# A change to a kernel

A Trainium2 kernel in raw Bass. Each change is traced through the code before it is run; then its result is given, and at the end why.

## The inputs

From the reference program:

~~~python
kernel_name = 'mk_gps_d4_gnn_r16_d9aa47'
~~~

The reference program's inputs, by name, type and shape:

~~~text
x: float32 [3125, 256]
src: int32 [100000]
dst: int32 [100000]
edge_attr_2: float32 [100000, 2]
L0_gnn_Wq: float32 [256, 256]
L0_gnn_Wk: float32 [256, 256]
L0_gnn_Wv: float32 [256, 256]
L0_gnn_Wo_w: float32 [256, 256]
L0_gnn_Wo_b: float32 [256]
L0_gnn_ln1_g: float32 [256]
L0_gnn_ln1_b: float32 [256]
L0_gnn_ln2_g: float32 [256]
L0_gnn_ln2_b: float32 [256]
L0_gnn_ffn_w1: float32 [256, 512]
L0_gnn_ffn_b1: float32 [512]
L0_gnn_ffn_w2: float32 [512, 256]
L0_gnn_ffn_b2: float32 [256]
L0_mix_wq: float32 [256, 256]
L0_mix_wk: float32 [256, 256]
L0_mix_wv: float32 [256, 256]
L0_mix_wo: float32 [256, 256]
L0_mix_bo: float32 [256]
L0_mix_ln_k_g: float32 [64]
L0_mix_ln_k_b: float32 [64]
L0_mix_ln_v_g: float32 [64]
L0_mix_ln_v_b: float32 [64]
L0_ffn_W_gat: float32 [256, 16]
L0_ffn_att_src: float32 [4, 4]
L0_ffn_att_dst: float32 [4, 4]
L0_ffn_b_gat: float32 [16]
L0_ffn_ln_gamma: float32 [16]
L0_ffn_ln_beta: float32 [16]
L0_ffn_W1: float32 [4, 256, 512]
L0_ffn_b1: float32 [4, 512]
L0_ffn_W2: float32 [4, 512, 256]
L0_ffn_b2: float32 [4, 256]
L0_ffn_edge_index: int32 [2, 65536]
L1_gnn_W: float32 [256, 256]
L1_gnn_b: float32 [256]
L1_mix_Wq: float32 [256, 256]
L1_mix_Wk: float32 [256, 256]
L1_mix_Wv: float32 [256, 256]
L1_mix_Wm: float32 [256, 256]
L1_mix_W1: float32 [512, 512]
L1_mix_W2: float32 [512, 256]
L1_mix_g1: float32 [256]
L1_mix_b1: float32 [256]
L1_mix_g2: float32 [256]
L1_mix_b2: float32 [256]
L1_ffn_sW1: float32 [256, 256]
L1_ffn_sb1: float32 [256]
L1_ffn_sW2: float32 [256, 128]
L1_ffn_sb2: float32 [128]
L1_ffn_sW3: float32 [128, 256]
L1_ffn_sb3: float32 [256]
L1_ffn_eW1: float32 [4, 256, 128]
L1_ffn_eb1: float32 [4, 128]
L1_ffn_eW2: float32 [4, 128, 64]
L1_ffn_eb2: float32 [4, 64]
L1_ffn_eW3: float32 [4, 64, 256]
L1_ffn_eb3: float32 [4, 256]
L1_ffn_gW: float32 [256, 4]
L1_ffn_gb: float32 [4]
L2_gnn_W_forward: float32 [64, 256]
L2_gnn_W_reverse: float32 [64, 256]
L2_gnn_attn_forward: float32 [1, 4, 64]
L2_mix_w_qkv: float32 [256, 768]
L2_mix_b_qkv: float32 [768]
L2_mix_norm_g: float32 [256]
L2_mix_norm_b: float32 [256]
L2_mix_w_fc1: float32 [256, 768]
L2_mix_b_fc1: float32 [768]
L2_mix_w_fc2: float32 [768, 256]
L2_mix_b_fc2: float32 [256]
L2_ffn_Wr: float32 [256, 8]
L2_ffn_br: float32 [8]
L2_ffn_ln_g: float32 [8, 256]
L2_ffn_ln_b: float32 [8, 256]
L2_ffn_W1: float32 [8, 256, 1024]
L2_ffn_b1: float32 [8, 1024]
L2_ffn_W2: float32 [8, 1024, 256]
L2_ffn_b2: float32 [8, 256]
L3_gnn_Wq: float32 [256, 256]
L3_gnn_bq: float32 [256]
L3_gnn_Wk: float32 [256, 256]
L3_gnn_bk: float32 [256]
L3_gnn_Wv: float32 [256, 256]
L3_gnn_bv: float32 [256]
L3_gnn_Wo: float32 [256, 256]
L3_gnn_bo: float32 [256]
L3_gnn_W1: float32 [256, 512]
L3_gnn_b1: float32 [512]
L3_gnn_W2: float32 [512, 256]
L3_gnn_b2: float32 [256]
L3_gnn_bn1_g: float32 [256]
L3_gnn_bn1_b: float32 [256]
L3_gnn_bn2_g: float32 [256]
L3_gnn_bn2_b: float32 [256]
L3_mix_t: float32 [4]
L3_mix_w_qkv: float32 [256, 384]
L3_mix_mem_kv: float32 [2, 4, 32, 4]
L3_mix_w_out: float32 [128, 256]
L3_mix_b_out: float32 [256]
L3_mix_g_out: float32 [256]
L3_mix_g_pre: float32 [256]
L3_ffn_attention_mask: float32 [8, 1, 1, 256]
L3_ffn_wr: float32 [256, 1]
L3_ffn_br: float32 [1]
L3_ffn_w1: float32 [256, 1024]
L3_ffn_b1: float32 [1024]
L3_ffn_w2: float32 [1024, 256]
L3_ffn_b2: float32 [256]
~~~

## The kernel

This version passes the check below. Parts that the changes do not touch are left out, as marked.

~~~python
from contextlib import ExitStack
import concourse.bass as bass
from concourse import mybir
F32 = mybir.dt.float32
BF16 = mybir.dt.bfloat16
I32 = mybir.dt.int32
ALU = mybir.AluOpType
ACT = mybir.ActivationFunctionType
AX = mybir.AxisListType
N = 3125
NP = 125
T = N // NP
D = 256
FAR = 1e30
class Scope:
# ... lines 16 to 33 left out
    def sb(self, n, shape, dtype=F32):
        return self.stack.enter_context(self.nc.sbuf_tensor(f"{self.name}_{n}", shape, dtype))
    def ps(self, n, shape, dtype=F32):
        return self.stack.enter_context(self.nc.psum_tensor(f"{self.name}_{n}", shape, dtype))
# ... lines 38 to 65 left out
STREAMS = 8
def edge_list(nc, k, name, G, J):
    def kept(n, shape):
        return nc.dram_tensor(f"{name}_{n}", shape, F32, kind="Internal").ap()
    room = G * NP * SLOTS
    return dict(G=G, J=J, room=room, starts=k.sb(f"{name}_starts", [128, T]), slots=kept("slots", (room + 128 * J, 4)),
                keys=kept("keys", (J, 128)), tiles=kept("tiles", (J, 128)), nodes=kept("nodes", (1, G * NP + 2)),
                fresh=kept("fresh", (G, NP)), ending=kept("ending", (G, NP)), first=kept("first", (1, G)))
def sort_edges(nc, edge, src, dst, attr, E, const, name, beside, inv_deg=None, clear=None):
    J, G, room = edge["J"], edge["G"], edge["room"]
# ... lines 76 to 78 left out
    with Scope(nc, name) as k:
        sb, sem = k.sb, k.sem
# ... lines 81 to 83 left out
        totals, wide = sb("totals", [T, STREAMS, 128]), sb("wide", [T, 128])
# ... lines 85 to 92 left out
            at = j.sb("at", [128, J, 2]) if attr is not None else None
# ... lines 94 to 193 left out
        with Scope(nc, name + "2") as j:
            hot_ready, counted = j.sem("hot_ready"), j.sem("counted")
            summed, based, degrees, rooted, rooting = (j.sem(n) for n in ("summed", "based", "degrees", "rooted", "rooting"))
            total, need, need_i, incl = j.sb("total", [T, 128]), j.sb("need", [T, 128]), j.sb("need_i", [T, 128], I32), j.sb("incl", [T, 128])
            excl, ones, base = j.sb("excl", [T, 128]), j.sb("ones", [T, 128]), j.sb("base", [T, 1])
            base_ps, starts_ps, deg_ps = (j.ps(n, [128, 512]) for n in ("base_ps", "starts_ps", "deg_ps"))
            with nc.Block() as block:
# ... lines 201 to 241 left out
                def _(pe):
# ... lines 243 to 250 left out
                    if inv_deg is not None:
                        pe.transpose(deg_ps[0:NP, 0:T], total[:, 0:NP], const["eye"][0:T, 0:T]).then_inc(degrees, 1)
# ... lines 253 to 257 left out
        with Scope(nc, name + "3") as j:
            hot_tT = j.sb("hot_tT", [T, 2, STREAMS * 128])
            key_row, tile_row = j.sb("key_row", [128, 3, STREAMS, 128]), j.sb("tile_row", [T, 3, STREAMS * 128])
            table = j.sb("table", [T, 2, STREAMS, 128])
# ... lines 262 to 268 left out
            with nc.Block() as block:
# ... lines 270 to 285 left out
                def _(act):
                    for i in range(GROUPS):
# ... lines 288 to 290 left out
                        act.copy(table[:, i % 2, :, :], S_ps[0:T, :, :]).then_inc(copied, 1)
# ... lines 292 to 330 left out
                            ins = dve.scalar_tensor_tensor(out=same[:, u, :], in0=key_row[:, i % 3, u, :], scalar=key[:, c:c + 1], in1=const["before"][:, :], op0=ALU.is_equal, op1=ALU.mult, accum_out=rank[:, n, u:u + 1])
# ... lines 332 to 337 left out
                def _(pool):
                    for i in range(GROUPS):
                        pool.wait_ge(placed, i + 1)
                        pool.nop(nofuse=True)
                        for u in range(STREAMS):
                            c = i * STREAMS + u
                            pool.indirect_dma_start(edge["slots"], bass.IndirectOffsetOnAxis(ap=where[:, c:c + 1], axis=0), load[:, c, :], None).then_inc(scattered, 16)
                    pool.wait_ge(scattered, 16 * J)
def row_tiles(k, edge, name):
    G = edge["G"]
# ... lines 348 to 350 left out
def edge_rows(nc, edge, const, name):
    G = edge["G"]
    data = edge["data"]
    count = G * NP
    with Scope(nc, name) as j:
        at_i, at = j.sb("at_i", [128, G], I32), j.sb("at", [128, G])
# ... lines 357 to 364 left out
        with nc.Block() as block:
# ... lines 366 to 394 left out
            def _(dve):
# ... lines 396 to 415 left out
                dve.tensor_copy(nodeT[0:G, :], t_ps[0:G, 0:NP]).then_inc(flat_ready, 1)
                dve.wait_ge(around, 32)
                dve.tensor_tensor(fresh[0:G, :], nodeT[0:G, :], prev[0:G, :], ALU.not_equal)
                dve.tensor_tensor(lastT[0:G, :], nodeT[0:G, :], nxt[0:G, :], ALU.not_equal).then_inc(lasts, 1)
                dve.drain()
                dve.tensor_scalar(ending[0:G, :], lastT[0:G, :], -FAR, None, ALU.mult)
                dve.tensor_scalar(fresh[0:G, :], fresh[0:G, :], -FAR, None, ALU.mult)
                dve.drain().then_inc(masks, 1)
                dve.wait_ge(across, 2)
# ... lines 425 to 431 stand in the diff
    WA = W + (H if tops else 0)
# ... lines 433 to 439 stand in the diff
        sb, ps, sem = k.sb, k.ps, k.sem
        own_rows = sb("rows", [128, ring, SLOTS, row_width])
        rows = [own_rows[:, n, :, :] for n in range(ring)] + list(more)
        hot = sb("hot", [128, HOTS, 2 * NP])
        hotT = sb("hotT", [128, 2, 2, 128]) if QW else None
        term = sb("term", [128, SLOTS, H])
        raised = sb("raised", [128, SLOTS, H])
        row_top = sb("row_top", [128, H])
        top = lent_top if lent_top is not None else sb("top", [128, 16, H])
# ... lines 449 to 466 stand in the diff
        masks = [sem(f"masks{n}") for n in range(2)]
        (hot_ready, turned, turned_sb, own_ready, own_used, topped, below_ready, weighed, message_ready, slot_summed, part_kept,
         flipped, scanned, flat_back, spread_ready, gap_ready, factor_ready, lowered, scaled, totalled, added) = (sem(n) for n in (
             "hot_ready", "turned", "turned_sb", "own_ready", "own_used", "topped", "below_ready", "weighed", "message_ready", "slot_summed", "part_kept",
             "flipped", "scanned", "flat_back", "spread_ready", "gap_ready", "factor_ready", "lowered", "scaled", "totalled", "added"))
        def values(g):
            if kind == "dot":
                return rows[g % RING][0:NP, :, D:2 * D]
            if kind == "add":
                return rows[g % RING][0:NP, :, 0:VW]
            return message[0:NP, g % 2, :, :]
# ... lines 478 to 483 stand in the diff
        with nc.Block() as block:
            @block.gpsimd
            def _(pool):
                for g in range(G):
                    n = g % RING
                    for s in range(SLOTS):
                        if g >= RING:
# ... lines 491 to 497 stand in the diff
            @block.sync
            def _(sp):
                if beside is not None:
                    beside.sync(sp)
                for b in range(BLOCKS):
                    n, m = b % 2, size[b] * NP
                    if b >= 2:
                        sp.wait_ge(scanned, b - 1)
                    for to, of in ((fresh, "fresh"), (ending, "ending")):
                        sp.dma_start(to[0:H, n, 0:m], along(edge[of][b * BLOCK:b * BLOCK + size[b], :].rearrange("g p -> (g p)"), H)).then_inc(masks[n], 16)
                    if inner is not None:
                        inner.sync(sp, (b - 1) * BLOCK, b * BLOCK)
                if inner is not None:
                    inner.sync(sp, (BLOCKS - 1) * BLOCK, G + 8)
                    inner.sync_end(sp)
            @block.tensor
            def _(pe):
                def turn(g):
                    pe.wait_ge(hot_ready, g + 1)
                    if g >= 2:
                        pe.wait_ge(turned_sb, g - 1)
                    for q in range(2):
                        ins = pe.transpose(turn_ps(g)[:, q, :], hot[0:NP, g % HOTS, q * NP:(q + 1) * NP], const["eye"][0:NP, 0:NP])
                    ins.then_inc(turned, 1)
                def own(g):
                    t = pe.value_load(ids[0:1, g:g + 1], min_val=0, max_val=T - 1)
                    pe.wait_ge(turned_sb, g + 1)
                    if g >= 2:
                        pe.wait_ge(own_used, g - 1)
                    for q in range(2):
                        ins = pe.matmul(own_ps[g % 2][0:NP, 0:QW], hotT[0:NP, g % 2, q, 0:NP], per_target[0:NP, bass.ds(t + q, 1), :].rearrange("p a w -> p (a w)"), start=(q == 0), stop=(q == 1))
                    ins.then_inc(own_ready, 1)
                def sum_slots(g):
                    pe.wait_ge(message_ready, g + 1)
                    if g >= 2:
                        pe.wait_ge(part_kept, g - 1)
                    if QW and g + 4 < G:
                        pe.wait_ge(turned_sb, g + 5)
                    for s in range(SLOTS):
                        ins = pe.matmul(part_ps(g), const["eye"][0:NP, 0:NP], values(g)[:, s, :], start=(s == 0), stop=(s == SLOTS - 1))
                    ins.then_inc(slot_summed, 1)
# ... lines 539 to 545 stand in the diff
                        g = b * BLOCK + q
                        ins = pe.transpose(topT_ps[0:H, q * NP:(q + 1) * NP], top[0:NP, g % 16, :], const["eye"][0:NP, 0:NP])
# ... lines 548 to 572 stand in the diff
                    if QW and 0 <= i + 3 < G:
                        own(i + 3)
                    if beside is not None:
                        beside.tensor(pe, i)
                    if inner is not None:
                        inner.tensor(pe, i)
            @block.scalar
            def _(act):
                def one_hot(g):
                    if g >= HOTS:
                        act.wait_ge(totalled, g - HOTS + 1)
                    act.activation(hot[0:NP, g % HOTS, :], const["ramp"][0:NP, 0:2 * NP], ACT.Abs, scale=-1.0, bias=edge["rel"][0:NP, g:g + 1])
                    act.drain()
# ... lines 586 to 592 stand in the diff
                    act.copy(hotT[0:NP, g % 2, :, 0:NP], turn_ps(g)).then_inc(turned_sb, 1)
                def weigh(g):
                    act.wait_ge(below_ready, g + 1)
                    if g:
                        act.wait_ge(message_ready, g)
                    act.activation(weight[0:NP, :, :], below[0:NP, g % 2, :, :], ACT.Exp).then_inc(weighed, 1)
                def keep(g):
                    act.wait_ge(slot_summed, g + 1)
                    if QW and g + 6 < G:
                        act.wait_ge(turned, g + 7)
                    if g >= PARTS:
                        act.wait_ge(totalled, g - PARTS + 1)
                    act.copy(part[0:NP, g % PARTS, 0:W].rearrange("p (h v) -> p h v", h=H)[:, :, 0:dv], part_ps(g).rearrange("p (h v) -> p h v", h=H)).then_inc(part_kept, 1)
                def factors(b):
# ... lines 607 to 627 stand in the diff
                    if beside is not None:
                        beside.scalar(act, i)
                    if inner is not None:
                        inner.scalar(act, i)
            @block.vector
            def _(dve):
                def score(g):
                    r, n = rows[g % RING], g % 2
                    dve.wait_ge(gathered[g % RING], 16 * SLOTS * (g // RING + 1))
                    if kind == "dot":
                        dve.wait_ge(own_ready, g + 1)
                        dve.tensor_tensor(r[0:NP, :, 0:D], r[0:NP, :, 0:D], own_ps[g % 2][0:NP, 0:D].unsqueeze(1).to_broadcast([NP, SLOTS, D]), ALU.mult).then_inc(own_used, 1)
# ... lines 640 to 644 left out
                    else:
                        if kind == "add":
                            dve.wait_ge(own_ready, g + 1)
                            dve.tensor_tensor(term[0:NP, :, :], r[0:NP, :, VW:VW + H], own_ps[g % 2][0:NP, 0:H].unsqueeze(1).to_broadcast([NP, SLOTS, H]), ALU.add).then_inc(own_used, 1)
# ... lines 649 to 667 left out
                def send(g):
                    n, r = g % 2, rows[g % RING]
                    dve.wait_ge(weighed, g + 1)
                    w = weight[0:NP, :, :]
                    if kind == "mix":
                        if g >= 2:
                            dve.wait_ge(slot_summed, g - 1)
                        for h in range(H):
                            ins = dve.tensor_tensor(message[0:NP, n, :, h * dv:(h + 1) * dv], r[0:NP, :, 0:dv], w[:, :, h:h + 1].to_broadcast([NP, SLOTS, dv]), ALU.mult)
                    else:
                        v = values(g).rearrange("p s (h v) -> p s h v", h=H)
# ... lines 679 to 684 stand in the diff
                    dve.wait_ge(flipped, b + 1)
                    dve.wait_ge(masks[n], 32 * (b // 2 + 1))
                    carry = low[0:H, :] if b == 0 else held[0:H, 1 - n:2 - n]
                    dve.tensor_tensor_scan(upto[0:H, 0:m], fresh[0:H, n, 0:m], topT_ps[0:H, 0:m], carry, ALU.add, ALU.max)
                    dve.drain()
                    dve.tensor_copy(held[0:H, n:n + 1], upto[0:H, m - 1:m])
                    if b:
                        dve.wait_ge(flat_back, b)
                    dve.tensor_tensor_scan(whole[0:H, 0:m][:, ::-1], ending[0:H, n, 0:m][:, ::-1], upto[0:H, 0:m][:, ::-1], -FAR, ALU.add, ALU.max).then_inc(scanned, 1)
# ... lines 694 to 698 left out
                def fall_behind(b):
# ... lines 700 to 703 left out
                    mine = top[0:NP, g % 16:g % 16 + size[b], :]
                    dve.tensor_tensor(gap[0:NP, 0:size[b], :], mine, back_ps[0:NP, 0:size[b] * H].rearrange("p (q h) -> p q h", h=H), ALU.subtract).then_inc(gap_ready, 1)
                def lower(b):
                    t = dve.value_load(ids[0:1, b * BLOCK:b * BLOCK + 1], min_val=0, max_val=T - 1)
                    at = acc[0:NP, bass.ds(t, 1), 0:W].rearrange("p a (h v) -> p (a h) v", h=H)
                    dve.wait_ge(lowered, b + 1)
                    dve.drain()
                    dve.tensor_tensor(at, at, fall[0:NP, b % 2, :].unsqueeze(2).to_broadcast([NP, H, dv + 1]), ALU.mult)
                    dve.drain()
# ... lines 713 to 743 stand in the diff
                    if inner is not None:
                        inner.vector(dve, i)
def sum_pass(nc, edge, table, acc, XT, X, heads, weights, const, name):
    G, data, ids = edge["G"], edge["data"], edge["tile_of"]
    RING, HOTS, PARTS, EPS = 4, 6, 3, 1e-5
    FIRST, SECOND, EACH, STAGES = 2, 29, 3, 12
    with Scope(nc, name) as k:
        rows = k.sb("rows", [128, RING, SLOTS, D])
        hot, part = k.sb("hot", [128, HOTS, 2 * NP]), k.sb("part", [128, PARTS, D])
# ... lines 753 to 759 left out
        stats, both = [[k.sb(f"{n}{s}", [128, w]) for s in range(2)] for n, w in (("stats", 6), ("both", 2))]
        rstd, offset = [[k.sb(f"{n}{s}", [128, 1]) for s in range(2)] for n in ("rstd", "offset")]
        part_ps = [k.ps(f"part_ps{n}", [128, 512]) for n in range(2)]
        total_ps = [k.ps(f"total_ps{n}", [128, 2, D]) for n in range(2)]
        bank = [k.ps(f"bank{n}", [128, 512]) for n in range(4)]
        gathered = [k.own_sem(f"gathered{n}") for n in range(RING)]
        hot_ready, slot_summed, part_kept, totalled, added = (k.sem(n) for n in ("hot_ready", "slot_summed", "part_kept", "totalled", "added"))
# ... lines 767 to 774 left out
        def beside(i, **stages):
# ... lines 776 to 787 left out
        with nc.Block() as block:
            @block.gpsimd
            def _(pool):
                for g in range(G):
                    for s in range(SLOTS):
                        if g >= RING:
                            pool.wait_ge(slot_summed, (g - RING) * SLOTS + s + 1)
                        pool.indirect_dma_start(rows[:, g % RING, s, :], None, table, bass.IndirectOffsetOnAxis(ap=data[:, g, s, 0:1].bitcast(I32), axis=0)).then_inc(gathered[g % RING], 16)
                for n in range(RING):
                    pool.wait_ge(gathered[n], 16 * SLOTS * len(range(n, G, RING)))
# ... lines 798 to 808 left out
            def _(pe):
                def sum_slots(g):
                    pe.wait_ge(gathered[g % RING], 16 * SLOTS * (g // RING + 1))
                    if g >= 2:
                        pe.wait_ge(part_kept, g - 1)
                    for s in range(SLOTS):
                        pe.matmul(part_ps[g % 2][0:NP, 0:D], const["eye"][0:NP, 0:NP], rows[0:NP, g % RING, s, :], start=(s == 0), stop=(s == SLOTS - 1)).then_inc(slot_summed, 1)
                def total(g):
                    pe.wait_ge(hot_ready, g + 1)
                    pe.wait_ge(part_kept, g + 1)
                    if g >= 2:
                        pe.wait_ge(added, g - 1)
                    for q in range(2):
                        ins = pe.matmul(total_ps[g % 2][0:NP, q, :], hot[0:NP, g % HOTS, q * NP:(q + 1) * NP], part[0:NP, g % PARTS, :], start=True, stop=True)
                    ins.then_inc(totalled, 1)
# ... lines 824 to 841 left out
                def turn(to, of, signal):
                    for q in range(2):
                        ins = pe.transpose(to[:, q * 128:q * 128 + NP], of[0:NP, q * 128:(q + 1) * 128], const["eye"][0:NP, 0:NP])
                    ins.then_inc(signal, 1)
# ... lines 846 to 893 left out
            def _(act):
                def keep_part(g):
                    act.wait_ge(slot_summed, (g + 1) * SLOTS)
                    if g >= PARTS:
                        act.wait_ge(totalled, g - PARTS + 1)
                    act.copy(part[0:NP, g % PARTS, :], part_ps[g % 2][0:NP, 0:D]).then_inc(part_kept, 1)
# ... lines 900 to 917 left out
                def apply(t):
                    act.wait_ge(ready, t + 1)
                    act.activation(n_t[0:NP, :], bank[2][0:NP, 0:D], ACT.Identity, bias=offset[0][0:NP, :], scale=rstd[0][0:NP, :]).then_inc(n_kept, 1)
# ... lines 921 to 931 left out
                def apply2(t):
                    act.wait_ge(ready2, t + 1)
                    act.activation(y_t[0:NP, :], bank[3][0:NP, 0:D], ACT.Identity, bias=offset[1][0:NP, :], scale=rstd[1][0:NP, :]).then_inc(y_kept, 1)
# ... lines 935 to 939 left out
            def _(dve):
                def one_hot(g):
                    if g >= HOTS:
                        dve.wait_ge(totalled, g - HOTS + 1)
                    dve.tensor_scalar(hot[0:NP, g % HOTS, :], const["ramp"][0:NP, 0:2 * NP], edge["rel"][0:NP, g:g + 1], None, ALU.is_equal).then_inc(hot_ready, 1)
                def add(g):
                    t = dve.value_load(ids[0:1, g:g + 1], min_val=0, max_val=T - 1)
                    at = acc[0:NP, bass.ds(t, 2), 0:D]
                    dve.wait_ge(totalled, g + 1)
                    if g:
                        dve.wait_ge(added, g)
                    dve.tensor_tensor(at, at, total_ps[g % 2][0:NP, :, :], ALU.add).then_inc(added, 1)
# ... lines 952 to 1017 left out
def flat(ap):
    return ap.rearrange("p a b -> p (a b)")
def along(row, parts):
    return row.unsqueeze(0).to_broadcast([parts] + list(row.shape))
def on_vector(nc, name, steps, loads=(), stores=(), roots=()):
    with Scope(nc, name) as k:
        asked, given = k.sem("asked"), k.sem("given")
        turn = [0]
        def root(dve):
            turn[0] += 1
            dve.drain().then_inc(asked, 1)
            dve.wait_ge(given, turn[0])
# ... lines 1030 to 1055 left out
    G = groups
# ... lines 1057 to 1100 left out
def row_norm(nc, x, out, name, gain, shift, eps, add_to):
    with Scope(nc, name) as k:
        stats, both = k.sb("stats", [128, T, 6]), k.sb("both", [128, T, 2])
# ... lines 1104 to 1107 left out
        with nc.Block() as block:
# ... lines 1109 to 1114 left out
            def _(act):
# ... lines 1116 to 1118 left out
                for t in range(1, T, 2):
                    act.activation(out[0:NP, t, :], x[0:NP, t, :], ACT.Identity, bias=offset[0:NP, t:t + 1], scale=rstd[0:NP, t:t + 1]).then_inc(applied, 1)
# ... lines 1121 to 1146 left out
def turn_rows(nc, rows, turned, const, name, halves=2):
    with Scope(nc, name) as k:
        bank = [k.ps(f"bank{b}", [128, 4, 128]) for b in range(4)]
# ... lines 1150 to 1213 left out
def put_rows(to, add=None):
    def put(dve, t, bank, bias):
        at = to[0:NP, t, 0:bank.shape[-1]]
# ... lines 1217 to 1226 left out
def perceptron(nc, parts, layers, E, func, y, name, gates=None, affine=None, aside=None):
# ... lines 1228 to 1233 left out
    size = [min(128, d) for d in dims]
# ... lines 1235 to 1387 left out
        bank = [k.ps(f"bank{m}", [128, 512]) for m in range(blocks)]
# ... lines 1389 to 1408 left out
        bank = [k.ps(f"bank{m}", [128, 512]) for m in range(blocks)]
# ... lines 1410 to 1425 left out
def keep_blocks(nc, mats, size, name, fill=0.0):
# ... lines 1427 to 1468 left out
def finish_heads(nc, acc, H, dv, out, name, eps=0.0, eps_rows=None, loads=()):
# ... lines 1470 to 1483 left out
def join_self(nc, acc, values, own, H, dv, slope, name):
    W = H * (dv + 1)
    with Scope(nc, name) as k:
        top, both, gone, own_w = (k.sb(n, [128, T, H]) for n in ("top", "both", "gone", "own_w"))
        old = acc[0:NP, 0:T, W:W + H]
        den = acc[0:NP, 0:T, 0:W].rearrange("p t (h v) -> p t h v", h=H)[:, :, :, dv]
        def tops(dve):
# ... lines 1491 to 1553 left out
        bank = [k.ps("bank0", [128, 512]), k.ps("bank1", [128, 512])]
# ... lines 1555 to 1595 left out
def rms_norm(nc, x, out, gain, name):
    with Scope(nc, name) as k:
        total, g_row = k.sb("total", [128, T]), k.sb("g", [128, D])
# ... lines 1599 to 1617 left out
class DenseStart:
    FIRST, EPS = 4, 1e-5
    LAST = 3 * T + FIRST
    def __init__(self, nc, k, I, X, const):
        self.nc, self.I, self.X, self.const = nc, I, X, const
        self.A, self.P2 = k.sb("A", [128, T, D]), k.sb("P2", [128, 2, D])
        self.table = nc.dram_tensor("a_table", (N + 1, 2 * D), F32, kind="Internal").ap()
# ... lines 1625 to 1638 left out
        self.stats, self.both, self.rstd, self.offset = k.sb("d_stats", [128, 6]), k.sb("d_both", [128, 2, 2]), k.sb("d_rstd", [128, 2]), k.sb("d_offset", [128, 2])
# ... lines 1640 to 1648 left out
    def turn(self, i, at):
        t, off = divmod(i - at, 3)
        return t if off == 0 and 0 <= t < T else None
    def sync(self, sp, i):
        I, rows = self.I, "(q p) n -> p q n"
# ... lines 1654 to 1826 left out
        self.start, self.I, self.X, self.A, self.P2, self.const = start, start.I, start.X, start.A, start.P2, start.const
    def room(self, k):
        self.xT, self.out, self.bo, self.a = k.sb("d_xT", [128, 2, 2, 128]), k.sb("d_out", [128, 2, D]), k.sb("d_bo", [1, D]), k.ps("d_bank_a", [128, 512])
        self.loaded, self.made, self.kept, self.added = (k.sem(n) for n in ("loaded", "made", "kept", "added"))
# ... lines 1831 to 1868 left out
def layer0_graph(nc, I, X, start, edge, const):
    with Scope(nc, "a0") as k:
        A, Q_all, Q, keys_values, parked = start.A, start.Q, start.Q[:, 0:T, :], start.table, start.parked
        with Scope(nc, "a3") as j:
            acc = j.sb("acc", [128, T + 1, 8 * 33])
# ... lines 1874 to 1880 left out
            edge_pass(nc, edge, keys_values, "dot", 8, 32, 2 * D, Q_all, 32 ** -0.5, acc, const, "ae", ring=3, more=[spare], lent=X[0:8, 16:24, :].rearrange("p a f -> p (a f)"),
                      lent_whole=flat(start.P2[0:8, :, :])[:, 0:BLOCK * NP], lent_top=X[:, 24, 0:128].rearrange("p (n h) -> p n h", h=8))
            finish_heads(nc, acc, 8, 32, Q, "a_fin", eps=1e-8, loads=[(X[0:NP, :, :], table_rows(parked))])
        B = Q
        with Scope(nc, "a4") as j:
            XT = j.sb("XT", [128, 2, N])
# ... lines 1887 to 1895 left out
        self.nc, self.I, self.XT = nc, I, XT
# ... lines 1897 to 1904 left out
        I, rows = self.I, "(q p) n -> p q n"
# ... lines 1906 to 1964 left out
def layer0_experts(nc, I, X, edge, const, lower):
    with Scope(nc, "b") as k:
        gates = k.sb("gates", [128, T, 4])
        table = nc.dram_tensor("b_table", (N + 1, 20), F32, kind="Internal").ap()
        h, a_dst, own = k.sb("h", [128, T, 20]), k.sb("a_dst", [128, T + 1, 4]), k.sb("own", [128, T, 4])
        acc, agg = k.sb("acc", [128, T + 1, 24]), k.sb("agg", [128, T, 16])
# ... lines 1971 to 1973 left out
        with Scope(nc, "bx") as j:
            XT = j.sb("XT", [128, 2, N])
            inner = BlockExperts(nc, j, I, XT, const)
            inner.load()
            with Scope(nc, "b1") as m:
                A = m.sb("A", [128, T, D])
# ... lines 1980 to 2024 left out
def layer1_graph(nc, I, X, inv_deg, edge, const):
    with Scope(nc, "c") as k:
        XT, acc = k.sb("XT", [128, 2, N]), k.sb("acc", [128, T + 1, D])
        b_row, heads = k.sb("b", [128, D]), k.sb("heads", [128, 2, 8])
        table = nc.dram_tensor("c_table", (N + 1, D), F32, kind="Internal").ap()
        acc_all, acc = acc, acc[:, 0:T, :]
# ... lines 2031 to 2098 left out
class ChannelMix:
    FIRST, SECOND, EACH, STAGES, EPS = 1, 39, 3, 9, 1e-5
    def __init__(self, nc, k, XT, X, I, const):
        self.XT, self.X, self.I, self.const = XT, X, I, const
# ... lines 2103 to 2111 left out
        self.stats, self.both, self.rstd, self.offset = k.sb("stats", [128, 6]), k.sb("both", [128, 2, 2]), k.sb("rstd", [128, 1]), k.sb("offset", [128, 1])
        self.n, self.nT, self.out = self.wq[:, 0, :], self.wq[:, 1, :].rearrange("p (q n) -> p q n", q=2), k.sb("out", [128, D])
        self.a, self.b = k.ps("bank_a", [128, 512]), k.ps("bank_b", [128, 512])
        (self.loaded, self.kv_made, self.kv_kept, self.grammed, self.lowered, self.powered, self.shared, self.turned, self.PT_kept, self.multiplied, self.M_kept) = (k.sem(n) for n in (
            "loaded", "kv_made", "kv_kept", "grammed", "lowered", "powered", "shared", "turned", "PT_kept", "multiplied", "M_kept"))
# ... lines 2117 to 2131 left out
        I, rows = self.I, "(q p) n -> p q n"
# ... lines 2133 to 2143 left out
        const, XT, a, b = self.const, self.XT, self.a, self.b
# ... lines 2145 to 2309 left out
def layer2_graph(nc, I, X, edge, const):
    with Scope(nc, "e") as k:
        XT = k.sb("XT", [128, 2, N])
        table = nc.dram_tensor("e_table", (N + 1, 136), F32, kind="Internal").ap()
        with Scope(nc, "e0") as j:
            A = j.sb("A", [128, T, D])
            tile_norm(nc, X, A, "e_norm")
            turn_rows(nc, A, XT, const, "e_turn")
        with Scope(nc, "e1") as j:
            W, f, r = j.sb("W", [128, 2, 136]), j.sb("f", [128, 2, 4]), j.sb("r", [128, 2, 4])
# ... lines 2320 to 2331 left out
        with Scope(nc, "e2") as j:
            acc, run, top = j.sb("acc", [128, T + 1, 4 * 65 + 4]), j.sb("run", [128, T, 4]), j.sb("top", [128, 4])
# ... lines 2334 to 2338 left out
            def tops(dve):
# ... lines 2340 to 2371 left out
def every_max(nc, run, top, const, name):
    with Scope(nc, name) as k:
# ... lines 2374 to 2376 left out
        with nc.Block() as block:
# ... lines 2378 to 2384 left out
            def _(dve):
                dve.tensor_reduce(mine[0:NP, :], run[0:NP, :, :].rearrange("p t h -> p h t"), AX.X, ALU.max).then_inc(first, 1)
# ... lines 2387 to 2395 left out
def route(nc, keep, gates, slot, share, tile_expert, const):
    BIG = float(1 << 20)
    with Scope(nc, "f_route") as k:
        run, total = k.sb("run", [128, T, 8]), k.sb("total", [128, T, 8])
# ... lines 2400 to 2403 left out
        within_ps, total_ps = k.ps("within_ps", [128, 512]), k.ps("total_ps", [128, 512])
        counted, spare_made = k.sem("counted"), k.sem("spare_made")
        with nc.Block() as block:
# ... lines 2407 to 2410 left out
            def _(pe):
                kept = keep[0:NP, :, :].rearrange("p t e -> p (t e)")
                pe.matmul(total_ps[:, 0:T * 8], const["ones"][0:NP, :], kept, start=True, stop=True).then_inc(counted, 1)
# ... lines 2414 to 2469 left out
def routed_rows(nc, A, slot, sorted_in, cleared, tile_expert, w1, w1_rows, loaded1):
    with Scope(nc, "f_send") as k:
        scattered = k.own_sem("scattered")
        with nc.Block() as block:
# ... lines 2474 to 2478 left out
            def _(pool):
                pool.wait_ge(cleared, 64)
                for t in range(T):
                    for c in range(2):
                        pool.indirect_dma_start(sorted_in, bass.IndirectOffsetOnAxis(ap=slot[:, t, c:c + 1], axis=0), A[:, t, :], None).then_inc(scattered, 16)
                pool.wait_ge(scattered, 16 * 2 * T)
def routed_experts(nc, sorted_in, sorted_out, w1, w2, b1, w1_rows, b2_rows, ln, tile_expert, lent, loaded1, loaded2, const):
    H = 1024 // 128
    space = flat(lent[:, :, :])
    def take(at, *shape):
        size = 1
# ... lines 2490 to 2494 left out
    with Scope(nc, "f_mlp") as k:
# ... lines 2496 to 2501 left out
        with nc.Block() as block:
# ... lines 2503 to 2525 left out
            def _(pe):
                def turn(i):
                    pe.wait_ge(came[i % 2], 32 * (i // 2 + 1))
                    if i >= 2:
                        pe.wait_ge(shifted, i - 1)
                    for j in range(2):
                        for q in range(2):
                            ins = pe.transpose(x_ps[i % 2][:, q, j * 128:(j + 1) * 128], rows[:, i % 2, j, q * 128:(q + 1) * 128], const["eye"][:, :])
                    ins.then_inc(across, 1)
# ... lines 2535 to 2595 left out
def joined_rows(nc, X, slot, share, sorted_out, back):
    RING = 8
    with Scope(nc, "f_join") as k:
        came, joined = [k.own_sem(f"came{n}") for n in range(RING)], k.sem("joined")
        with nc.Block() as block:
            @block.gpsimd
            def _(pool):
                for n in range(2 * T):
                    if n >= RING:
                        pool.wait_ge(joined, n - RING + 1)
                    pool.indirect_dma_start(back[:, n % RING, :], None, sorted_out, bass.IndirectOffsetOnAxis(ap=slot[:, n % T, n // T:n // T + 1], axis=0)).then_inc(came[n % RING], 16)
                for n in range(RING):
                    pool.wait_ge(came[n], 16 * len(range(n, 2 * T, RING)))
            @block.vector
            def _(dve):
                for n in range(2 * T):
# ... lines 2612 to 2614 left out
                    dve.wait_ge(came[n % RING], 16 * (n // RING + 1))
                    dve.scalar_tensor_tensor(out=X[0:NP, t, :], in0=back[0:NP, n % RING, :], scalar=share[0:NP, t, c:c + 1], in1=X[0:NP, t, :], op0=ALU.mult, op1=ALU.add).then_inc(joined, 1)
def layer2_experts(nc, I, X, const, lower, sorted_in, sorted_out, cleared):
    with Scope(nc, "f") as k:
# ... lines 2619 to 2626 left out
        with Scope(nc, "f2") as j:
            XT = j.sb("XT", [128, 2, N])
# ... lines 2629 to 2631 left out
            with Scope(nc, "f3") as s:
                total = s.sb("total", [128, T])
# ... lines 2634 to 2655 left out
def layer3_graph(nc, I, X, edge, const):
    with Scope(nc, "g") as k:
        A, B = k.sb("A", [128, T, D]), k.sb("B", [128, T, D])
        table = nc.dram_tensor("g_table", (N + 1, 264), F32, kind="Internal").ap()
        tile_norm(nc, X, A, "g_norm")
        with Scope(nc, "g1") as j:
            s, own = j.sb("s", [128, T + 1, 8]), j.sb("own", [128, T, 8])
            s_all, s = s, s[:, 0:T, :]
            acc = j.sb("acc", [128, T + 1, 272])
            with Scope(nc, "g2") as m:
                XT, VS = m.sb("XT", [128, 2, N]), m.sb("VS", [128, T, 264])
# ... lines 2667 to 2669 left out
                def scores(dve):
                    dve.tensor_tensor(B[0:NP, :, :], B[0:NP, :, :], VS[0:NP, :, 0:D], ALU.mult)
                    dve.drain()
                    dve.reduce_sum(s[0:NP, :, :], B[0:NP, :, :].rearrange("p t (h e) -> p t h e", h=8), axis=AX.X)
                    dve.drain()
                    dve.tensor_scalar(s[0:NP, :, :], s[0:NP, :, :], 32 ** -0.5, None, ALU.mult)
                    dve.drain()
                    dve.tensor_scalar(own[0:NP, :, :], s[0:NP, :, :], 2.0, None, ALU.mult)
                    dve.tensor_copy(VS[0:NP, :, D:264], s[0:NP, :, :])
                on_vector(nc, "g_s", scores)
# ... lines 2680 to 2686 stand in the diff
        with Scope(nc, "g3") as j:
            XT, C = j.sb("XT", [128, 2, N]), j.sb("C", [128, T, D])
            turn_rows(nc, B, XT, const, "g_turn2")
            project(nc, halves(XT), I["L3_gnn_Wo"], D, put_rows(B, add=A), "g_o", bias=I["L3_gnn_bo"])
            node_norm(nc, B, C, I["L3_gnn_bn1_g"], I["L3_gnn_bn1_b"], const, "g_bn1")
            turn_rows(nc, B, XT, const, "g_turn3")
            experts(nc, XT, [(I["L3_gnn_W1"], I["L3_gnn_b1"]), (I["L3_gnn_W2"], I["L3_gnn_b2"])], 1, ACT.Relu, B, "g_mlp")
            node_norm(nc, B, C, I["L3_gnn_bn2_g"], I["L3_gnn_bn2_b"], const, "g_bn2")
            add_rows(nc, X, B, "g_add", also=A)
        with Scope(nc, "g4") as j:
            XT = j.sb("XT", [128, 2, N])
# ... lines 2698 to 2706 left out
            G, GT, M2, w_out = j.sb("G", [128, 1, 129]), j.sb("GT", [128, 128]), j.sb("M2", [128, 1, D]), j.sb("w_out", [128, D])
# ... lines 2708 to 2712 left out
            def tops(dve):
# ... lines 2714 to 2763 left out
def layer3_tokens(nc, I, X, const):
    KEEP = max(1, N // 2) - 1
    with Scope(nc, "h") as k:
        XT, gates = k.sb("XT", [128, 2, N]), k.sb("gates", [128, T, 1])
        stored_w = nc.dram_tensor("h_w", (N, 1), F32, kind="Internal").ap()
        with Scope(nc, "h1") as j:
            A = j.sb("A", [128, T, D])
# ... lines 2771 to 2777 left out
        with Scope(nc, "h2") as j:
            every, same = j.sb("every", [128, N]), j.sb("same", [128, N])
            below, here = j.sb("below", [128, 128]), j.sb("here", [128, 2, 128])
            more, ties, near = j.sb("more", [128, T]), j.sb("ties", [128, T]), j.sb("near", [128, T])
# ... lines 2782 to 2810 left out
def program(nc, I, out):
    with Scope(nc, "net") as k:
        const = dict(eye=k.sb("eye", [128, 128]), ones=k.sb("ones", [128, 128]), before=k.sb("before", [128, 128]),
                     ramp=k.sb("ramp", [128, 256]), up=k.sb("up", [128, 1]), zeros=k.sb("zeros", [1, 512]))
        lower = {4: k.sb("lower4", [128, 4, 4]), 8: k.sb("lower8", [128, 8, 8])}
        X, inv_deg = k.sb("X", [128, T, D]), k.sb("inv_deg", [128, T])
# ... lines 2817 to 2819 left out
        with nc.Block() as block:
            @block.gpsimd
            def _(pool):
                for n, E in enumerate((4, 8)):
                    pool.memset(lower[E][:, :, :], 1.0).then_inc(cut, 1)
# ... lines 2825 to 2892 left out
~~~

## The check

Each version is built for the chip and then run in the instruction-level simulator with its race detector on. The run must end, and the outputs must be finite and agree with the reference within bounds. A version can fail by a data race, a semaphore race, a deadlock, NaN or inf, wrong values, a read of memory that it has not written, or a refusal by the build. The simulator fills memory that was never written with NaN and refuses most reads of bytes that still belong to an earlier tile.

## Change 1, to the kernel above

~~~diff
--- before.py
+++ after.py
@@ -425,7 +425,7 @@
                 dve.tensor_copy(edge["last"][0:NP, :], l_ps[0:NP, 0:G])
 FLOOR = -1e20
 BLOCK = 4
-def edge_pass(nc, edge, table, kind, H, dv, row_width, per_target, scores, acc, const, name, ring, more=(), lent=None, lent_whole=None, lent_top=None, tops=False, beside=None, inner=None):
+def edge_pass(nc, edge, table, kind, H, dv, row_width, per_target, scores, acc, const, name, ring, more=(), lent=None, lent_whole=None, lent_top=None, tops=False, beside=None, inner=None, late=False, lent_part=None):
     G, data, ids = edge["G"], edge["data"], edge["tile_of"]
     VW = H * dv
     W = H * (dv + 1)
@@ -433,7 +433,9 @@
     QW = {"dot": D, "add": H, "mix": 0}[kind]
     BLOCKS = (G + BLOCK - 1) // BLOCK
     RING = ring + len(more)
-    HOTS, PARTS = 14, 8
+    HOTS, PARTS = (20, 16) if late else (14, 8)
+    AT = dict(flip=4, scan=5, flip_back=7, fall=9, factors=10, scale=11, total=12, lower=13, add=14) if late else dict(flip=3, scan=3, flip_back=4, fall=5, factors=5, scale=6, total=7, lower=6, add=7)
+    END = G + AT["add"] + 1
     floor = 0.0 if kind == "dot" else FLOOR
     size = [min(BLOCK, G - b * BLOCK) for b in range(BLOCKS)]
     with Scope(nc, name) as k:
@@ -449,18 +451,21 @@
         below = sb("below", [128, 2, SLOTS, H])
         product = sb("product", [128, SLOTS, 68]) if kind == "mix" else None
         message = sb("message", [128, 2, SLOTS, VW]) if kind == "mix" else None
-        part = sb("part", [128, PARTS, WA])
+        part = lent_part if lent_part is not None else sb("part", [128, PARTS, WA])
         bounds = lent if lent is not None else sb("bounds", [8, 4 * BLOCK * NP])
         fresh, ending = (bounds[0:8, n * 2 * BLOCK * NP:(n + 1) * 2 * BLOCK * NP].rearrange("h (b m) -> h b m", b=2) for n in range(2))
         low = sb("low", [8, 1])
         upto, held, whole = sb("upto", [8, BLOCK * NP]), sb("held", [8, 2]), lent_whole if lent_whole is not None else sb("whole", [8, BLOCK * NP])
         rise, spread, d_hot = sb("rise", [8, 1]), sb("spread", [8, 8]), sb("d_hot", [8, NP])
         gap, factor, fall = sb("gap", [128, BLOCK, H]), sb("factor", [128, 2, BLOCK, H]), sb("fall", [128, 2, H])
-        to_act = [ps(f"to_act{n}", [128, 512]) for n in range(2)]
-        own_ps = [ps(f"own_ps{n}", [128, 512]) for n in range(2)] if QW else None
+        to_act = [ps(f"to_act{n}", [128, 512]) for n in range(1 if late else 2)]
+        own_bank = [ps(f"own_ps{n}", [128, 512]) for n in range(1 if late else 2)] if QW else None
+        own_ps = own_bank if not late else [own_bank[0][:, n * 64:n * 64 + 64] for n in range(2)]
         weight = ps("weight", [128, SLOTS, 64])[:, :, 0:H] if inner is None else sb("weight", [128, SLOTS, H])
-        topT_ps = back_ps = ps("topT_ps", [128, 512])
-        total_ps = ps("total_ps", [128, 2, 512 if inner is None else 256])
+        topT_ps = ps("topT_ps", [128, 512])
+        back_ps = own_bank[0][:, 128:256] if late else topT_ps
+        totals = ps("total_ps", [128, 4 if late else 2, 512 if inner is None else 256])
+        total_ps = [totals[:, n:n + 2, :] for n in ((0, 2) if late else (0, 0))]
         if inner is not None:
             inner.room(k)
         gathered = [k.own_sem(f"gathered{n}") for n in range(RING)]
@@ -478,6 +483,8 @@
         def part_ps(g):
             return to_act[(g + 1) % 2][0:NP, 0:VW]
         def turn_ps(g):
+            if late:
+                return to_act[0][0:NP, (g % 2) * 256:(g % 2) * 256 + 256].rearrange("p (q n) -> p q n", q=2)[:, :, 0:NP]
             return to_act[(g + 1) % 2][0:NP, D:512].rearrange("p (q n) -> p q n", q=2)[:, :, 0:NP]
         def block_of(g):
             return g // BLOCK, g % BLOCK
@@ -491,7 +498,7 @@
                             if kind == "mix":
                                 pool.wait_ge(message_ready, g - RING + 1)
                             elif s == 0:
-                                pool.wait_ge(slot_summed, g - RING + 1)
+                                pool.wait_ge(message_ready if late else slot_summed, g - RING + 1)
                         pool.indirect_dma_start(rows[n][:, s, :], None, table, bass.IndirectOffsetOnAxis(ap=data[:, g, s, 0:1].bitcast(I32), axis=0)).then_inc(gathered[n], 16)
                 for n in range(RING):
                     pool.wait_ge(gathered[n], 16 * SLOTS * len(range(n, G, RING)))
@@ -539,7 +546,9 @@
                 def flip(b):
                     last = b * BLOCK + size[b] - 1
                     pe.wait_ge(topped, last + 1)
-                    if b:
+                    if b and late:
+                        pe.wait_ge(scanned, b)
+                    elif b:
                         pe.wait_ge(gap_ready, b)
                         pe.wait_ge(lowered, b)
                     for q in range(size[b]):
@@ -548,25 +557,30 @@
                     ins.then_inc(flipped, 1)
                 def flip_back(b):
                     pe.wait_ge(spread_ready, b + 1)
+                    if b and late:
+                        pe.wait_ge(gap_ready, b)
+                        pe.wait_ge(lowered, b)
                     for q in range(size[b]):
                         pe.transpose(back_ps[0:NP, q * H:(q + 1) * H], whole[0:H, q * NP:(q + 1) * NP], const["eye"][0:H, 0:H])
                     pe.matmul(back_ps[0:NP, 64:64 + H], d_hot[0:H, :], spread[0:H, 0:H], start=True, stop=True).then_inc(flat_back, 1)
                 def total(g):
                     pe.wait_ge(scaled, g + 1)
-                    if g:
+                    if late and g >= 2:
+                        pe.wait_ge(added, g - 1)
+                    elif g and not late:
                         pe.wait_ge(added, g)
                     for q in range(2):
-                        ins = pe.matmul(total_ps[0:NP, q, 0:WA], hot[0:NP, g % HOTS, q * NP:(q + 1) * NP], part[0:NP, g % PARTS, :], start=True, stop=True)
+                        ins = pe.matmul(total_ps[g % 2][0:NP, q, 0:WA], hot[0:NP, g % HOTS, q * NP:(q + 1) * NP], part[0:NP, g % PARTS, :], start=True, stop=True)
                     ins.then_inc(totalled, 1)
-                for i in range(-5, G + 8):
-                    if 0 <= i - 7 < G:
-                        total(i - 7)
+                for i in range(-5, END):
+                    if 0 <= i - AT["total"] < G:
+                        total(i - AT["total"])
                     for b in range(BLOCKS):
-                        if i == b * BLOCK + 3:
+                        if i == b * BLOCK + AT["flip"]:
                             flip(b)
-                        if i == b * BLOCK + 4:
+                        if i == b * BLOCK + AT["flip_back"]:
                             flip_back(b)
-                    if 0 <= i - 1 < G:
+                    if 0 <= i - 1 < G and not late:
                         sum_slots(i - 1)
                     if QW and 0 <= i + 5 < G:
                         turn(i + 5)
@@ -586,7 +600,7 @@
                     act.activation(hot[0:NP, g % HOTS, :], hot[0:NP, g % HOTS, :], ACT.Relu, scale=-1.0, bias=const["ones"][0:NP, 0:1]).then_inc(hot_ready, 1)
                 def turned_copy(g):
                     act.wait_ge(turned, g + 1)
-                    if 0 <= g - 6 < G:
+                    if 0 <= g - 6 < G and not late:
                         act.wait_ge(slot_summed, g - 5)
                     if g >= 2:
                         act.wait_ge(own_ready, g - 1)
@@ -607,21 +621,23 @@
                     act.wait_ge(gap_ready, b + 1)
                     if b >= 2:
                         act.wait_ge(scaled, (b - 1) * BLOCK)
+                    if late and b * BLOCK + size[b] > PARTS:
+                        act.wait_ge(totalled, b * BLOCK + size[b] - PARTS)
                     if tops:
                         for q in range(size[b]):
                             g = b * BLOCK + q
                             act.activation(part[0:NP, g % PARTS, W:WA], back_ps[0:NP, q * H:(q + 1) * H], ACT.Copy, scale=edge["last"][0:NP, g:g + 1])
                     act.activation(factor[0:NP, b % 2, 0:size[b], :], gap[0:NP, 0:size[b], :], ACT.Exp).then_inc(factor_ready, 1)
                     act.activation(fall[0:NP, b % 2, :], back_ps[0:NP, 64:64 + H], ACT.Exp).then_inc(lowered, 1)
-                for i in range(-6, G + 8):
+                for i in range(-6, END):
                     if 0 <= i + 1 < G:
                         weigh(i + 1)
                     if QW and 0 <= i + 4 < G:
                         turned_copy(i + 4)
-                    if 0 <= i - 2 < G:
+                    if 0 <= i - 2 < G and not late:
                         keep(i - 2)
                     for b in range(BLOCKS):
-                        if i == b * BLOCK + 5:
+                        if i == b * BLOCK + AT["factors"]:
                             factors(b)
                     if 0 <= i + 6 < G:
                         one_hot(i + 6)
@@ -679,6 +695,10 @@
                         ins = dve.tensor_tensor(v, v, w.unsqueeze(3).to_broadcast([NP, SLOTS, H, dv]), ALU.mult)
                     if g >= PARTS:
                         dve.wait_ge(totalled, g - PARTS + 1)
+                    if late:
+                        dve.drain()
+                        sums = part[0:NP, g % PARTS, 0:W].rearrange("p (h v) -> p h v", h=H)[:, :, 0:dv]
+                        dve.reduce_sum(sums, values(g).rearrange("p s (h v) -> p h v s", h=H), axis=AX.X)
                     dve.reduce_sum(part[0:NP, g % PARTS, 0:W].rearrange("p (h v) -> p h v", h=H)[:, :, dv], w.rearrange("p s h -> p h s"), axis=AX.X).then_inc(message_ready, 1)
                 def scan(b):
                     n, m = b % 2, size[b] * NP
@@ -713,31 +733,32 @@
                 def scale(g):
                     b, q = block_of(g)
                     dve.wait_ge(factor_ready, b + 1)
-                    dve.wait_ge(part_kept, g + 1)
+                    if not late:
+                        dve.wait_ge(part_kept, g + 1)
                     p = part[0:NP, g % PARTS, 0:W].rearrange("p (h v) -> p h v", h=H)
                     dve.tensor_tensor(p, p, factor[0:NP, b % 2, q, :].unsqueeze(2).to_broadcast([NP, H, dv + 1]), ALU.mult).then_inc(scaled, 1)
                 def add(g):
                     t = dve.value_load(ids[0:1, g:g + 1], min_val=0, max_val=T - 1)
                     at = acc[0:NP, bass.ds(t, 2), 0:WA]
                     dve.wait_ge(totalled, g + 1)
-                    dve.tensor_tensor(at, at, total_ps[0:NP, :, 0:WA], ALU.add).then_inc(added, 1)
+                    dve.tensor_tensor(at, at, total_ps[g % 2][0:NP, :, 0:WA], ALU.add).then_inc(added, 1)
                 dve.memset(low[:, :], -FAR)
-                for i in range(-4, G + 8):
+                for i in range(-4, END):
                     if 0 <= i + 1 < G:
                         score(i + 1)
                     if 0 <= i < G:
                         send(i)
                     for b in range(BLOCKS):
-                        if i == b * BLOCK + 5:
+                        if i == b * BLOCK + AT["fall"]:
                             fall_behind(b)
-                    if 0 <= i - 6 < G:
-                        scale(i - 6)
-                    if 0 <= i - 7 < G:
-                        add(i - 7)
+                    if 0 <= i - AT["scale"] < G:
+                        scale(i - AT["scale"])
+                    if 0 <= i - AT["add"] < G:
+                        add(i - AT["add"])
                     for b in range(BLOCKS):
-                        if i == b * BLOCK + 6:
+                        if i == b * BLOCK + AT["lower"]:
                             lower(b)
-                        if i == b * BLOCK + 3:
+                        if i == b * BLOCK + AT["scan"]:
                             scan(b)
                     if beside is not None:
                         beside.vector(dve, i)
@@ -2680,7 +2701,7 @@
                 project(nc, halves(XT), I["L3_gnn_Wv"], D, put_rows(VS), "g_v", bias=I["L3_gnn_bv"])
                 fill(nc, [(acc[:, :, :], 0.0), (s_all[:, T, :], 0.0)])
                 on_vector(nc, "g_st", lambda dve: None, stores=[(table_rows(table[0:N, :]), VS[0:NP, :, :]), (table[N:N + 1, :], const["zeros"][0:1, 0:264])])
-            edge_pass(nc, edge, table, "add", 8, 32, 264, s_all, 0.2, acc, const, "ge", ring=5, tops=True)
+            edge_pass(nc, edge, table, "add", 8, 32, 264, s_all, 0.2, acc, const, "ge", ring=5, tops=True, late=True, lent_part=flat(B[:, :, :])[:, 0:16 * 272].rearrange("p (n w) -> p n w", n=16))
             on_vector(nc, "g_own", lambda dve: None, loads=[(B[0:NP, :, :], table_rows(table[0:N, :])[:, :, 0:D])])
             join_self(nc, acc, B, own[0:NP, :, :], 8, 32, 0.2, "g_join")
             finish_heads(nc, acc, 8, 32, B, "g_fin")
~~~

### Trace

1. The diff, hunk by hunk.
 - Signature: `late`, `lent_part` added.
 - Constants: `HOTS, PARTS` become 20, 16; table `AT` of stage offsets; `END = G + 15`.
 - Buffers: `part` may be lent; `to_act` drops to one bank; `own_ps` becomes two 64-column slices of one bank; `back_ps` becomes columns 128:256 of that bank; `totals` takes 4 banks, `total_ps` two pairs.
 - `turn_ps`: both parities in `to_act[0]`, columns 0:256 and 256:512.
 - Pool: rows are reused on `message_ready`.
 - PE: `flip` waits `scanned`; `flip_back` takes over the `gap_ready`/`lowered` waits; `total(g)` waits `added` at g-1; `sum_slots` is off.
 - ACT: the `slot_summed` wait and `keep` are off; `factors` gains a `totalled` wait.
 - DVE: `send` gains a drain and a `reduce_sum` over slots; `scale` drops `part_kept`; `add` reads `total_ps[g % 2]`; offsets change.
 - Call: "ge" gets `late=True` and a part buffer in `B`.

2. Lent buffer. `flat(B)[:, 0:16*272]` is 4352 of 25*256 = 6400 columns, shaped [128, 16, 272]. WA = 8*33 + 8 = 272, so the shape matches. Does anyone need B meanwhile? After the scores, the next printed use of B is the load in "g_own", which overwrites rows 0:NP after this pass. Who writes the 272 columns before `total` reads them? The new `reduce_sum` writes 0:dv per head, the older one writes column dv, and `factors` writes 264:272 through `tops`. All three precede `scaled`, since `scale` waits `factor_ready`. Closed.

3. Part slots. `send(16)` waits `totalled` >= 1, so slot 0 has been read. `factors(4)` waits `totalled` >= 16+4-16 = 4, so slots 0..3 are free. `total(0)` sits at PE i = 12 and `send(16)` at DVE i = 16, so no cycle appears. `one_hot(20)` at ACT i = 14 needs `total(0)`. That needs `scale(0)` at DVE i = 11, behind `score(12)` and `send(11)`, whose one-hots were issued long before. No deadlock here.

4. Block chain, b = 1. `flip(1)` at PE i = 8 waits `topped` 8, which is `score(7)` at DVE i = 6, and `scanned` 1 from DVE i = 5. `flip_back(1)` at PE i = 11 waits `gap_ready` 1 (DVE i = 9) and `lowered` 1 (ACT i = 10). ACT at i = 10 has first passed `weigh(11)`, which needs `score(11)` and so `own(11)` at PE i = 8. This goes forward. `lower(1)` at DVE i = 17 follows `add(3)` in the same trip and precedes `add(4)` at i = 18. Stage order holds.

5. Rows. With `sum_slots` gone, only DVE reads the values. `message_ready` is on the last instruction of `send`, after the reduction over `values(g)`. A drain stands between the multiply and that reduction. `score(g)` precedes on the same queue. Closed by `dve.drain()` and the increment.

6. `total_ps`. Pairs 0:2 and 2:4 of [128, 4, 512] are separate banks. `total(2)` waits `added` >= 1, so pair 0 is free of `add(0)`. Closed for PSUM. The weaker wait had a second effect, though. Formerly `total(g)` waited `added` >= g, and `add(g)` waited `totalled` >= g+1, so `add(g)` began only after `add(g-1)` had completed. Is anything left of that? `at = acc[0:NP, bass.ds(t, 2), 0:WA]` is read and written by each add, and consecutive groups can name the same or adjoining tiles. `total(g)` now implies only that `add(g-2)` is complete. In the main trips `send(i)` contains a drain before the next add. In the tail i >= G, `send` no longer runs. At i = G+12 and G+13 come `add(G-2)` and `add(G-1)`; `scale` ended at i = G+10. `lower` falls at 4b+13, so its drain can stand before only one of the last adds. For example, with G = 4m the last `lower` is at i = G+9, before the last four adds. `add(G-1)` then reads `acc` after `add(G-2)` with only a register load and an already satisfiable `totalled` wait between them. The Trainium skill's VectorE page says the pipeline flush does not make a same-engine read after write safe without a semaphore. `sum_pass`, which double-buffers the same way, has `dve.wait_ge(added, g)` in its add; here there is none. This stands as an unordered pair.

7. `turn_ps` in one bank. Can PE write one half while ACT reads the other? `turn(g)` waits `turned_sb` >= g-1, meaning copy g-2 is done. For g = 1: `turn(1)` waits `hot_ready` 2 only, while `turned_copy(0)` waits `turned` >= 1 and reads columns 0:256 of the same bank. ACT order at trip i is `turned_copy(i+4)` then `one_hot(i+6)`: `one_hot(1)` comes at i = -5 and `turned_copy(0)` at i = -4. So the `hot_ready` that releases `turn(1)` precedes copy 0, and the two are free to overlap.

8. A middle trip, g = 20. `turn(21)` at PE i = 16 has behind it `own(18)` (`turned_sb` >= 19) and its own wait `turned_sb` >= 20, so copy 19 is done and copy 20 is not. `turned_copy(20)` waits `turned` >= 21 and `own_ready` >= 19, both met before `turn(21)` need finish. Nothing orders a PE write and an ACT read of one bank in partitions 0:125. The Trainium skill's PSUM page says two engines on one bank and quadrant collide even at disjoint columns. The former form used `to_act[(g + 1) % 2]`, so neighbours were in different banks, and `keep` had `act.wait_ge(turned, g + 7)` to hold off a write to other columns of its bank.

9. `own_ps`. `own(g)` waits `own_used` >= g-1, so score g-2 has read. `own(1)` writes columns 64:72 while `score(0)` on DVE may be reading columns 0:8 of the same bank; `own_ready` >= 1 suffices for that read. The same collision arises at every g. `back_ps` in columns 128:256 adds more: `fall_behind(b)` on DVE and `factors(b)` on ACT read there, with no wait holding back PE's `own` for later groups.

10. Legality. fp32 reductions into SBUF from a rearranged view and PE outputs within one bank raise no objection. Known PSUM banks: 1 + 1 + 1 + 4, plus `weight`; SLOTS is not printed, so that count stays open.

11. Weighing. Data flow, slot reuse and block order hold. The bank sharing of steps 7 to 9 leaves PE writes unordered against ACT and DVE reads, starting in the very first groups. The unordered adds of step 6 come only in the tail. The forecast is a data race, met first as a PSUM bank conflict on `to_act[0]` or the shared own bank.

Verdict before the run: it fails with a data race (chance of passing: 10 in 100).

### Result

The version failed with a data race.

~~~text
PsumBankConflict: PSUM bank conflict (core 0): PE WRITE(ge_to_act0) and the earlier Activation READ(ge_to_act0) both use PSUM bank 0, partitions 0-31, and nothing orders them: the earlier instruction is Activation instruction #4267 and engine PE is only synchronized with Activation instructions through #4266.
Prior Instruction I-101256 : ACT TensorCopy wait:S[ge_turned]>=1 out=[dt.float32@ge_hotT_set:[[512, 125], [128, 2], [1, 125]]] in=[dt.float32@ge_to_act0_set:[[512, 125], [128, 2], [1, 125]]]  update:S[ge_turned_sb]++1
Current Instruction I-96443 :  PE Matmult wait:S[ge_hot_ready]>=2 out=[dt.float32@ge_to_act0_set+256:[[512, 125], [1, 125]]] in=[dt.float32@net_eye_set:[[128, 125], [1, 125]], dt.float32@ge_hot_set+250:[[5000, 125], [1, 125]]] start_tensor_calc=True stop_tensor_calc=True is_transpose=True tile_size=(128, 128) tile_position=(0, 0) 
~~~

## Trying a fix

Step 7 found it: prior I-101256 is `turned_copy(0)`, current I-96443 is `turn(1)`, whose `ge_hot_ready` >= 2 covers ACT only through #4266. Steps 9 and 6 name the own-bank and `acc` slips; readers must finish first, and `back_ps` must leave the own bank.

~~~diff
--- before.py
+++ after.py
@@ -435,5 +435,5 @@
     RING = ring + len(more)
     HOTS, PARTS = (20, 16) if late else (14, 8)
-    AT = dict(flip=4, scan=5, flip_back=7, fall=9, factors=10, scale=11, total=12, lower=13, add=14) if late else dict(flip=3, scan=3, flip_back=4, fall=5, factors=5, scale=6, total=7, lower=6, add=7)
+    AT = dict(flip=4, scan=5, flip_back=7, fall=8, factors=8, scale=11, total=12, lower=13, add=14) if late else dict(flip=3, scan=3, flip_back=4, fall=5, factors=5, scale=6, total=7, lower=6, add=7)
     END = G + AT["add"] + 1
     floor = 0.0 if kind == "dot" else FLOOR
@@ -464,5 +464,5 @@
         weight = ps("weight", [128, SLOTS, 64])[:, :, 0:H] if inner is None else sb("weight", [128, SLOTS, H])
         topT_ps = ps("topT_ps", [128, 512])
-        back_ps = own_bank[0][:, 128:256] if late else topT_ps
+        back_ps = topT_ps
         totals = ps("total_ps", [128, 4 if late else 2, 512 if inner is None else 256])
         total_ps = [totals[:, n:n + 2, :] for n in ((0, 2) if late else (0, 0))]
@@ -522,5 +522,7 @@
                 def turn(g):
                     pe.wait_ge(hot_ready, g + 1)
-                    if g >= 2:
+                    if late and g:
+                        pe.wait_ge(turned_sb, g)
+                    elif g >= 2:
                         pe.wait_ge(turned_sb, g - 1)
                     for q in range(2):
@@ -530,5 +532,7 @@
                     t = pe.value_load(ids[0:1, g:g + 1], min_val=0, max_val=T - 1)
                     pe.wait_ge(turned_sb, g + 1)
-                    if g >= 2:
+                    if late and g:
+                        pe.wait_ge(own_used, g)
+                    elif g >= 2:
                         pe.wait_ge(own_used, g - 1)
                     for q in range(2):
@@ -547,7 +551,5 @@
                     last = b * BLOCK + size[b] - 1
                     pe.wait_ge(topped, last + 1)
-                    if b and late:
-                        pe.wait_ge(scanned, b)
-                    elif b:
+                    if b:
                         pe.wait_ge(gap_ready, b)
                         pe.wait_ge(lowered, b)
@@ -742,4 +744,6 @@
                     at = acc[0:NP, bass.ds(t, 2), 0:WA]
                     dve.wait_ge(totalled, g + 1)
+                    if late and g:
+                        dve.wait_ge(added, g)
                     dve.tensor_tensor(at, at, total_ps[g % 2][0:NP, :, 0:WA], ALU.add).then_inc(added, 1)
                 dve.memset(low[:, :], -FAR)
~~~

Copy g-1 now precedes `turn(g)`, score g-1 precedes `own(g)`, and add g-1 precedes add g. `back_ps` returns to the `topT_ps` bank, guarded by `gap_ready` and `lowered`. The new risk is deadlock: `flip(b+1)` at trip 4b+8 needs `factors(b)`, now at ACT trip 4b+8, whose copy needs only `turn(4b+12)` at PE trip 4b+7. The bank count is unchanged. Left-out waits in `score` and `fall_behind` remain the main doubt. Chance of passing: 80 in 100.

The patched version passed the check.

The run confirms the patched version in the check; it was not run on a chip. It cures the bank faults and gives up turn/copy and own/score overlaps, a `back_ps` outside the `topT_ps` bank, and flips ahead of `factors`. "needs only `turn(4b+12)`" is false: that copy also waits `own_ready` >= 4b+11. Some lines of `score` and `fall_behind` are left out, so the printed code cannot show every wait there; for those the pass in the check is the only evidence. `flip_back`'s `gap_ready`/`lowered` waits are now redundant.

## Why change 1 failed

The rule comes from the message and the Trainium skill's PSUM page: two engines on one bank and quadrant collide even at disjoint columns. In the passing kernel `to_act[(g + 1) % 2]` and two `own_ps` banks kept neighbouring groups apart, so waits on g-2 sufficed. That page reports errors and wrong data, so a chip whose accesses overlap is harmed too.

The trace in hindsight. The forecast was right, and step 7 decided it, naming the exact pair and the trips -5 and -4.

One description in step 8 is false: `act.wait_ge(turned, g + 7)` does not "hold off a write". It holds ACT's read back until `turn(g + 6)` has already written that bank.

Step 10 left the bank count open. Besides `weight`, the old code has 2+2+1+2 = 7 banks and the late code 1+1+1+4 = 7; this version was built and reached the simulator.

Step 9's conflicts on the own bank and step 6's unordered adds follow from the code, but the failing run stopped before showing either. The patched version orders both, in the same patch as the reported fault, so its pass does not test them one by one.

To carry over. When two alternating PSUM buffers are merged into one bank, recheck each wait that was counted for two buffers: unless some other wait orders them, a wait on item g-2 leaves PE's write for g free to collide with another engine's read for g-1 in the same bank and quadrant, whatever the columns.
